# A change to a kernel

A Trainium2 kernel in raw Bass. Each change is traced through the code before it is run; then its result is given, and at the end why.

## The inputs

From the reference program:

~~~python
kernel_name = 'mk_adaln_ffn_d2_seqx_r4_a1afc7'
~~~

The reference program's inputs, by name, type and shape:

~~~text
x: float32 [32, 64, 1024]
cond_128: float32 [32, 128]
fside_S_0: float32 [64]
L0_cond_weight: float32 [64, 16, 9]
L0_cond_c_weight: float32 [64, 128]
L0_ffn_weight: float32 [1024, 1024]
L0_ffn_bias: float32 [1024]
L0_ffn_lora_A: float32 [3, 16, 1024]
L0_ffn_lora_B: float32 [3, 1024, 16]
L0_ffn_lora_start_indices: int32 [4]
L1_cond_W0: float32 [128, 128]
L1_cond_b0: float32 [128]
L1_cond_W1: float32 [128, 128]
L1_cond_b1: float32 [128]
L1_cond_W2: float32 [128, 8]
L1_cond_b2: float32 [8]
L1_cond_weight: float32 [8, 64, 64, 1]
L1_cond_bias_k: float32 [8, 64]
L1_ffn_A: float32 [64, 16, 1024]
L1_ffn_B: float32 [64, 1024, 16]
L1_ffn_Wr: float32 [64, 1024]
~~~

## The kernel

This version passes the check below. Parts that the changes do not touch are left out, as marked.

~~~python
from contextlib import ExitStack
import concourse.bass as bass
from concourse import mybir
F32 = mybir.dt.float32
F32R = mybir.dt.float32r
I32 = mybir.dt.int32
ALU = mybir.AluOpType
ACT = mybir.ActivationFunctionType
AX_X = mybir.AxisListType.X
P = 128
NB, C, L = 32, 64, 1024
GROUPS = 4
GB = NB // GROUPS
NT = GB * C // P
TOK = NT * P
CG, CI, TAPS = 4, 16, 9
PH = 8
Q = L // PH
NCH = L // P
HALF = 512
KR_E, RANK, TOPK = 64, 16, 16
LORA = 3 * 16
FIRST = (("ident", 128), ("cond", 32), ("c_weight", 64), ("fside", 1), ("frow", 64), ("b0", 1), ("b1", 1), ("w2", 8), ("b2", 8))
LATER = (("mix_b", 64), ("batch_row", 32), ("adapter", 1), ("one", 1), ("mix_w", 512))
LORA_LO = 64
LORA_M = LORA_LO + LORA
KC = 8
PIECES = 24
SLOTS = 4
RAWS = 2
ITEMS = 24
QUARTER = TOK // 2
STEPS = 36
RAW = {0: 0, 1: 1, 2: 2, 3: 3, 8: 6, 9: 7, **{n: n - 6 for n in range(14, 22)}, 22: 16, 23: 17, 24: 18, 25: 19,
       32: 22, 33: 23}
RAWS_G = len(RAW)
KEPT = {4: 0, 5: 1, 6: 4, 7: 5, 10: 2, 11: 3, 12: 6, 13: 7,
        26: 14, 27: 15, 28: 8, 29: 9, 30: 12, 31: 13, 34: 10, 35: 11}
RAW_AT = {n: r for r, n in enumerate([*RAW, STEPS, STEPS + 1, STEPS + 2, STEPS + 3])}
S1, S2, S3, S4 = 0, 1, 2, 3
CHUNKS = (4, 5, 6, 7, 0, 1, 2, 3)
LAG = 3
WARM_UP = 12
GATES = 4
NEG = -3.0e38
def adaln_ffn_kernel(nc, conv_x, x, taps, pieces, first_consts, hidden_w, later_consts, lora_a, lora_b,
                     starts, wr, expand, spread, out):
    with ExitStack() as ctx:
        def sb(name, shape, dt=F32):
            return ctx.enter_context(nc.sbuf_tensor(name, shape, dt))
        def sem(name):
            return ctx.enter_context(nc.semaphore(name))
        raw = sb("raw", [P, RAWS, L])
        piece_hi = sb("piece_hi", [P, SLOTS, L], F32R)
        piece_lo = sb("piece_lo", [P, SLOTS, L], F32R)
        x1 = sb("x1", [P, NT, L])
        conv_in = sb("conv_in", [P, GB, CG, Q + 1])
        u_hi = sb("u_hi", [P, NCH, TOK], F32R)
        u_lo = sb("u_lo", [P, NCH, TOK], F32R)
        v_hi = sb("v_hi", [P, NCH, TOK], F32R)
        v_lo = sb("v_lo", [P, NCH, TOK], F32R)
        work = sb("work", [P, NCH, TOK])
        partial = sb("partial", [P, 2, HALF])
        toep = sb("toep", [P, CG, 2, P])
        ones = sb("ones", [P, P])
        cond_bc = sb("cond_bc", [P, GB, C])
        mixb_bc = sb("mixb_bc", [P, GB, C])
        agg = sb("agg", [P, NT, C])
        agg_part = sb("agg_part", [P, NT, C])
        blockdiag = sb("blockdiag", [P, NT, P])
        lora_a_r = sb("lora_a_r", [P, PH, LORA_M], F32R)
        lora_m1 = sb("lora_m1", [P, L], F32R)
        lora_m2 = sb("lora_m2", [P, L], F32R)
# ... lines 74 to 79 left out
        left = sb("left", [P, 2, NT, KR_E])
# ... lines 81 to 95 left out
        def columns(tile, names, name):
            at = 0
            for n, w in names:
                if n == name:
                    return tile[:, at:at + w]
                at += w
# ... lines 102 to 115 left out
        banks = [ctx.enter_context(nc.psum_tensor(f"bank{i}", [P, HALF], F32)) for i in range(8)]
        s_first = sem("s_first")
        s_hidden_w = sem("s_hidden_w")
        s_taps = [sem(f"s_taps{cg}") for cg in range(CG)]
# ... lines 120 to 156 left out
        s_stored = [sem(f"s_stored{i}") for i in range(4)]
        s_f = sem("s_f")
        s_o = sem("s_o")
        s_cond_bc = sem("s_cond_bc")
        s_piece_hi = sem("s_piece_hi")
        s_piece_lo = sem("s_piece_lo")
        s_piece_used = sem("s_piece_used")
        s_convin = [sem(f"s_convin{t}") for t in range(NT)]
        s_conv = sem("s_conv")
        s_lora_h = sem("s_lora_h")
        s_lora_masked = sem("s_lora_masked")
        s_lora_s = sem("s_lora_s")
        s_lora_lo = sem("s_lora_lo")
        s_ffn = sem("s_ffn")
        s_fin = sem("s_fin")
        s_bd = sem("s_bd")
        s_mix = sem("s_mix")
        s_item = sem("s_item")
        s_hi = sem("s_hi")
# ... lines 176 to 189 left out
        gates = nc.dram_tensor("gates", (KR_E, TOK), F32, kind="Internal").ap()
        kept = nc.dram_tensor("kept", (16, 2, P, L), F32, kind="Internal").ap()
        def raw_landed(eng, g, r):
            eng.wait_ge(s_raw[r % RAWS], g * (16 * 10) + 16 * (r // RAWS - 1))
        def step_used(eng, g, n):
            if n < 14:
                eng.wait_ge(s_win, g * 42 + (3 * (n // 2) + (1, 3)[n % 2] - 42))
            elif n < 22:
                eng.wait_ge(s_h, g * NCH + n - 13)
            else:
                eng.wait_ge(s_win, g * 42 + (3 * (n // 2 - 4) + (1, 3)[n % 2] - 42))
        def piece_used(eng, n):
            if 8 <= n < 16:
                eng.wait_ge(s_h, n - 7)
            elif n in (19, 23):
                eng.wait_ge(s_fin, n - 15)
            else:
                eng.wait_ge(s_piece_used, (n if n < 8 else n - 8 - (n > 19)) + 1)
        def won(eng, g, stage, prod, s):
            eng.wait_ge(s_win, g * 42 + (21 * stage + 3 * prod + 2 + s - 42))
        def u_conv(u, b):
            return u[:, :, b * C:(b + 1) * C].rearrange("p j (g o) -> p g j o", g=CG)
        def quarter(th, kh):
            return work[:, 4 * kh:4 * kh + 4, th * QUARTER:(th + 1) * QUARTER]
        def sum_part(part, i):
            return part[:, 2 * i:2 * i + 2, :].rearrange("p a (b c) -> p (a b) c", c=QUARTER)
        def weights(tile, i):
            return tile[:, 2 * i:2 * i + 2, :].rearrange("p a n -> p (a n)")
        def raw_first(n):
            return partial[:, :, :].rearrange("p s n -> p (s n)") if n % 3 == 2 else raw[:, n % 3, :]
        def raw_weights(unit, i):
            if unit == 0:
                return weights(work, i)
            return conv_in[:, :, :, :].rearrange("p b g q -> p (b g q)")[:, i * L:(i + 1) * L]
        def kept_hi(unit, i):
            return weights((v_hi, u_hi, v_hi, u_hi)[unit], i)
        def kept_lo(unit, i):
            return weights((v_lo, u_lo, v_lo, u_lo)[unit], i)
        def load_taps(eng, cg):
            tap, ci = CI, taps.shape[2] * CI
            windows = bass.AP(taps.tensor, taps.offset + cg * CI * ci, [[tap, PH], [ci, CI], [1, 2 * P]])
            eng.dma_start(toep[:, cg].rearrange("r h n -> r (h n)"), windows).then_inc(s_taps[cg], 16)
        def settled(eng):
            eng.sem_inc(s_settled, 1)
        CONV0, MIX0, H0 = 0, 8, 16
        CONV_BANKS = (2, 3, 6, 7, 2, 3, 6, 7)
        FIRST_H_BANKS = (0, 1, 2, 3, 5, 7, 4, 6)
        H_BANKS = (2, 3, 6, 7, 4, 5, 2, 3)
        block = ctx.enter_context(nc.Block())
        @block.sync
        def _(sp):
            def load_raw(r, piece):
                sp.dma_start(raw[:, r % RAWS, :], pieces[piece]).then_inc(s_raw[r % RAWS], 16)
            def load_conv_in(g, t):
                sp.dma_start(conv_in[:, 2 * t:2 * t + 2].rearrange("p b g q -> p (b g q)"),
                             conv_x[bass.ds(g, 1), t].rearrange("a p n -> (a p) n")).then_inc(s_convin[t], 16)
            def load_x(g, th, h):
                cols = slice(h * HALF, (h + 1) * HALF)
                sp.dma_start(x1[:, 2 * th:2 * th + 2, cols],
                             x[g:g + 1, 2 * th:2 * th + 2, :, cols].rearrange("a t p n -> p (a t) n")
                             ).then_inc(s_x[2 * th + h], 16)
            def next_x(g, th, h):
                sp.wait_ge(s_stored[2 * th + h], g * 32 + 32)
                load_x(g + 1, th, h)
            def store(g, t, h, read):
                sp.wait_ge(s_o, g * 22 + read)
                cols = slice(h * HALF, (h + 1) * HALF)
                sp.dma_start(out[bass.ds(g, 1), t, :, cols].rearrange("a p n -> (a p) n"),
                             x1[:, t, cols]).then_inc(s_stored[2 * (t // 2) + h], 16)
            def fetch(g, n):
                step_used(sp, g, n - SLOTS)
                sp.dma_start(piece_hi[:, n % SLOTS, :].bitcast(F32), kept[KEPT[n], 0]).then_inc(s_fetched[n % SLOTS], 16)
                sp.dma_start(piece_lo[:, n % SLOTS, :].bitcast(F32), kept[KEPT[n], 1]).then_inc(s_fetched[n % SLOTS], 16)
            def lo_done(r_lo):
                sp.wait_ge(s_piece_lo, r_lo)
            def cond_bias(g):
                sp.wait_ge(s_item, g * ITEMS + CONV0 + GB)
                sp.dma_start(cond_bc[:, :, :].rearrange("p b c -> p (b c)"),
                             spread[0:1, bass.ds((g + 1) * GB * C, GB * C)].to_broadcast([P, GB * C])
                             ).then_inc(s_cond_bc, 16)
            def mix_bias(g):
                sp.wait_ge(s_item, g * ITEMS + MIX0 + NCH)
                sp.dma_start(mixb_bc[:, :, :].rearrange("p b c -> p (b c)"),
                             spread[1:2, bass.ds((g + 1) * GB * C, GB * C)].to_broadcast([P, GB * C])
                             ).then_inc(s_mixb_bc, 16)
            def first_raw(n):
                sp.dma_start(raw_first(n), pieces[n]).then_inc(s_raw[n % 3], 16)
            def load_weights(unit, i):
                piece = (0, 0, 16, 16)[unit] + (0, 4, 2, 6)[i] + unit % 2
                sp.dma_start(raw_weights(unit, i), pieces[piece]).then_inc(s_comb_in[i], 16)
            def keep_weights(unit, step):
                i = (0, 1, 3, 2)[step]
                at = (0, 0, 8, 8)[unit] + 2 * step + unit % 2
                sp.wait_ge(s_comb_lo, 4 * unit + step + 1)
                sp.dma_start(kept[at, 0], kept_hi(unit, i).bitcast(F32)).then_inc(s_comb[i], 16)
                sp.dma_start(kept[at, 1], kept_lo(unit, i).bitcast(F32)).then_inc(s_comb[i], 16)
            load_conv_in(0, 0)
            load_taps(sp, 1)
# ... lines 288 to 300 left out
            def first_group():
                def next_raw(n):
                    lo_done(n - 2 + (n >= 26))
                    if n < PIECES:
                        first_raw(n)
                    else:
                        load_raw(n, n - PIECES)
                next_raw(3)
                next_raw(4)
                sp.wait_ge(s_lo, CONV0 + GB)
                for i in range(4):
                    load_weights(0, i)
# ... lines 313 to 374 left out
                def next_raw(n):
                    r = RAW_AT[n]
                    lo_done(g * RAWS_G + (3 + r))
                    load_raw(r, RAW[n % STEPS])
# ... lines 379 to 454 left out
        def _(pool):
# ... lines 456 to 461 left out
            def adapters():
                step = 0
                def then(ins, wait=True):
                    nonlocal step
                    ins.then_inc(s_adapter, 1)
                    step += 1
                    if wait:
                        pool.wait_ge(s_adapter, step)
# ... lines 470 to 497 left out
            def onto_diagonal():
                for b in range(2):
                    rows = slice(b * C, (b + 1) * C)
                    pool.tensor_copy(blockdiag[rows, :, rows], agg[rows, :, :]).then_inc(s_bd, 1)
            adapters()
            pool.wait_ge(s_att, 4)
# ... lines 504 to 507 left out
            for g in range(GROUPS):
                pool.wait_ge(s_conv, g * GB + 1)
                onto_diagonal()
                if g < GROUPS - 1:
# ... lines 512 to 519 left out
            def split_raw(g, n):
                r = RAW_AT[n]
                raw_landed(act, g, r)
                act.activation(piece_hi[:, n % SLOTS, :], raw[:, r % RAWS, :], ACT.Copy).then_inc(s_piece_hi, 1)
            def split_hi(g, item, to, of):
                act.wait_ge(s_item, g * ITEMS + item + 1)
                act.activation(to, of, ACT.Copy).then_inc(s_hi, 1)
            def conv_hi(g, b):
                split_hi(g, CONV0 + b, u_conv(u_hi, b), u_conv(work, b))
            def sums_hi(g, at):
                for i, done in ((S1, 1), (S2, 3), (S4, 4), (S3, 4)):
                    act.wait_ge(s_sum, g * 8 - 8 + at + done)
                    of = (quarter(1, 1), quarter(0, 0), quarter(1, 0), quarter(0, 1))[i]
                    act.activation(sum_part(v_hi, i), of, ACT.Copy).then_inc(s_sum_hi, 1)
            def first_product(g, stage, to):
                if stage:
                    act.wait_ge(s_f, g * 24 + 24)
                else:
                    act.wait_ge(s_o, g * 22)
                for s in range(2):
                    won(act, g, stage, 0, s)
                    act.activation(partial[:, s, :], banks[to[s]][:, :], ACT.Copy).then_inc(s_partial, 1)
            def lora_parts(g):
                act.wait_ge(s_lora_masked, g + 1)
                act.activation(lora_s1[0:LORA_M, :], lora_h[0:LORA_M, :], ACT.Identity,
                               bias=ecol[0:LORA_M, 0:1]).then_inc(s_lora_s, 1)
                act.activation(lora_s2[LORA_LO:LORA_M, :], lora_h[0:LORA, :], ACT.Copy).then_inc(s_lora_s, 1)
            def score_out(g, bank):
                act.wait_ge(s_score, g + 1)
                act.activation(score_t[:, :], banks[bank][:, :], ACT.Copy).then_inc(s_score_t, 1)
            def gates_exp(g):
                act.wait_ge(s_topk, 7 * g + 3)
                for t in range(NT):
                    act.activation(expd[:, t, :], left[:, 1, t, :], ACT.Exp,
                                   bias=stat[:, 0, t:t + 1]).then_inc(s_exp, 1)
            def gates_out(g, bank):
                act.wait_ge(s_gate_t, g + 1)
                act.activation(gate_t, banks[bank][0:KR_E, :], ACT.Copy).then_inc(s_gate_hi, 1)
                act.wait_ge(s_gate_hi, g + 1)
                act.dma_start(gates, gate_t).then_inc(s_gates_out, 16)
            def spread_gates(c):
                rows = gates[c * 8:(c + 1) * 8, None, :].to_broadcast([8, RANK, TOK])
                act.dma_start(gate_x[:, c % GATES, :], rows).then_inc(s_gate_x[c % GATES], 16)
            def gated_hi(g, c):
                split_hi(g, H0 + c, u_hi[:, c, :], work[:, c, :])
                if c + GATES < NCH:
                    spread_gates(c + GATES)
            def combined_hi(unit, step):
                i = (0, 1, 3, 2)[step]
                act.wait_ge(s_comb_sum, 4 * unit + step + 1)
                act.activation(kept_hi(unit, i), raw_weights(unit, i), ACT.Copy).then_inc(s_comb_hi, 1)
            def first_group():
                def hidden(n):
                    act.wait_ge(s_p_hid, n + 1)
                    if n == 0:
                        act.wait_ge(s_first, 16)
                    act.activation(hid[:, n, :], banks[0][:, 0:NB], ACT.Gelu, bias=(b0s, b1s)[n]).then_inc(s_hid, 1)
                def spread_first():
                    act.wait_ge(s_p_ctx_bc, 1)
                    act.activation(cond_bc[:, :, :].rearrange("p b c -> p (b c)"), banks[1][:, :],
                                   ACT.Copy).then_inc(s_ctx_bc, 1)
                def biases_out(n, ready, step, done):
                    act.wait_ge(ready, step)
                    act.dma_start(spread[n:n + 1, :].rearrange("a (b c) -> (a b) c", c=C), biases[:, n, :]).then_inc(done, 16)
                def mix_bias():
                    act.wait_ge(s_out_mixb, 16)
                    act.dma_start(mixb_bc[:, :, :].rearrange("p b c -> p (b c)"),
                                  spread[1:2, 0:GB * C].to_broadcast([P, GB * C])).then_inc(s_mixb_bc, 16)
                def logits_exp():
                    act.wait_ge(s_att, 1)
                    act.activation(att[:, 0, :], banks[2][0:NB, 0:KC], ACT.Exp, bias=attstat[:, 0:1],
                                   accum_out=attstat[:, 1:2]).then_inc(s_att_exp, 1)
                def const_hi(n):
                    if n != 2:
                        act.wait_ge((s_lora_a, s_lora_b, None, s_wr)[n], 16)
                    if n == 0:
                        act.wait_ge(s_ones, 4)
                    to, of = ((lora_a_r[:, :, 0:LORA], lora_a_raw), (lora_m1[:, :], lora_b_stage),
                              (lora_m2[0:LORA_LO, :], x1[0:LORA_LO, 1, :]), (wr_r[:, :, 0:KR_E], wr_raw))[n]
                    act.activation(to, of, ACT.Copy).then_inc(s_const_hi, 1)
                def split_first(n):
                    act.wait_ge(s_raw[n % 3], 16 * (n // 3 + 1))
                    if n >= SLOTS:
                        piece_used(act, n - SLOTS)
                    act.activation(piece_hi[:, n % SLOTS, :], raw_first(n), ACT.Copy).then_inc(s_piece_hi, 1)
# ... lines 605 to 675 left out
                def next_split(n):
                    step_used(act, g, n - SLOTS)
                    split_raw(g, n)
# ... lines 679 to 729 left out
        def _(dve):
            dve.wait_ge(s_ones, 4)
            def split_raw(g, n):
                r = RAW_AT[n]
                dve.wait_ge(s_piece_hi, g * RAWS_G + (5 + r))
                dve.tensor_tensor(piece_lo[:, n % SLOTS, :], raw[:, r % RAWS, :],
                                  piece_hi[:, n % SLOTS, :].bitcast(F32), ALU.subtract).then_inc(s_piece_lo, 1)
            def split_lo(g, item, to, of, hi):
                dve.wait_ge(s_hi, g * ITEMS + item + 1)
                dve.tensor_tensor(to, of, hi, ALU.subtract).then_inc(s_lo, 1)
            def conv_item(b, bank):
                bias = cond_bc[:, b:b + 1, :].rearrange("p a (g o) -> p (a g) o", g=CG)
                dve.tensor_tensor(u_conv(work, b),
                                  banks[bank][:, :].rearrange("p (g j o) -> p g j o", g=CG, j=PH),
                                  bias[:, :, None, :].to_broadcast([P, CG, PH, CI]), ALU.add).then_inc(s_item, 1)
            def conv_lo(g, b):
                split_lo(g, CONV0 + b, u_conv(u_lo, b), u_conv(work, b), u_conv(u_hi, b).bitcast(F32))
            def masked(g, bank):
                dve.wait_ge(s_lora_h, g + 1)
                mask = lora_mask[0:LORA_M, bass.ds(g * GB, GB)]
                dve.tensor_tensor(lora_h[0:LORA_M, :].rearrange("p (b c) -> p b c", b=GB),
                                  banks[bank][0:LORA_M, :].rearrange("p (b c) -> p b c", b=GB),
                                  mask[:, :, None].to_broadcast([LORA_M, GB, C]), ALU.mult).then_inc(s_lora_masked, 1)
            def lora_rest(g):
                dve.wait_ge(s_lora_s, 2 * g + 1)
                dve.wait_ge(s_lora_masked, g + 1)
                dve.tensor_tensor(lora_s2[0:LORA, :], lora_h[0:LORA, :], lora_s1[0:LORA, :].bitcast(F32),
                                  ALU.subtract).then_inc(s_lora_lo, 1)
            def add(of, t, h, done):
                half = x1[:, t, h * HALF:(h + 1) * HALF]
                dve.tensor_tensor(half, half, of, ALU.add).then_inc(done, 1)
            def add_partial(bank, s, done):
                dve.tensor_tensor(partial[:, s, :], partial[:, s, :], banks[bank][:, :], ALU.add).then_inc(done, 1)
            def mix_item(g, i, c, bank):
                dve.wait_ge(s_mix, g * NCH + i + 1)
                dve.tensor_tensor(work[:, c, :], banks[bank][:, :], mixb_bc[:, :, :].rearrange("p b c -> p (b c)"),
                                  ALU.add).then_inc(s_item, 1)
            def mix_lo(g, i, c):
                split_lo(g, MIX0 + i, v_lo[:, c, :], work[:, c, :], v_hi[:, c, :].bitcast(F32))
# ... lines 769 to 810 left out
            def gated(g, c, bank):
                dve.wait_ge(s_h, g * NCH + c + 1)
                dve.wait_ge(s_gate_x[c % GATES], g * (16 * NCH // GATES) + 16 * (c // GATES + 1))
                dve.tensor_tensor(work[:, c, :], banks[bank][:, :], gate_x[:, c % GATES, :], ALU.mult).then_inc(s_item, 1)
            def gated_lo(g, c):
                split_lo(g, H0 + c, u_lo[:, c, :], work[:, c, :], u_hi[:, c, :].bitcast(F32))
# ... lines 817 to 829 left out
            def combined_lo(unit, step):
                i = (0, 1, 3, 2)[step]
                dve.wait_ge(s_comb_hi, 4 * unit + step + 1)
                dve.tensor_tensor(kept_lo(unit, i), raw_weights(unit, i), kept_hi(unit, i).bitcast(F32),
                                  ALU.subtract).then_inc(s_comb_lo, 1)
            def first_group():
                def context():
                    dve.wait_ge(s_first, 16)
                    dve.wait_ge(s_p_ctx, 1)
                    dve.tensor_scalar(ctx_t[0:C, :], banks[3][0:C, 0:GB], fs[0:C], None, ALU.add).then_inc(s_ctx, 1)
                    dve.wait_ge(s_ctx, 1)
                    dve.tensor_tensor(diag, ident[0:C, None, 0:C].to_broadcast([C, GB, C]),
                                      ctx_t[0:C, :, None].to_broadcast([C, GB, C]), ALU.mult).then_inc(s_ctx, 1)
                def rest_of_context():
                    dve.wait_ge(s_p_ctx, 2)
                    dve.tensor_copy(biases[:, 0, :], banks[2][0:NB, 0:C]).then_inc(s_ctx, 1)
                def softmax_max():
                    dve.wait_ge(s_p_logit, 1)
                    dve.tensor_reduce(attstat[:, 0:1], banks[2][0:NB, 0:KC], AX_X, ALU.max, negate=True).then_inc(s_att, 1)
                def softmax():
                    dve.wait_ge(s_att_exp, 1)
                    dve.reciprocal(attstat[:, 2:3], attstat[:, 1:2]).then_inc(s_att, 1)
                    dve.wait_ge(s_att, 2)
                    dve.tensor_scalar(att[:, 1, :], att[:, 0, :], attstat[:, 2:3], None, ALU.mult).then_inc(s_att, 1)
                    dve.wait_ge(s_att, 3)
                    dve.tensor_tensor(att_diag[0:NB], ident[0:NB, 0:NB, None].to_broadcast([NB, NB, KC]),
                                      att[:, 1, None, :].to_broadcast([NB, NB, KC]), ALU.mult).then_inc(s_mixb, 1)
                def mix_weights():
                    dve.wait_ge(s_p_att, 1)
                    dve.tensor_copy(att_t[0:KC, :], banks[6][0:KC, 0:NB]).then_inc(s_mixb, 1)
                    dve.wait_ge(s_p_att, 2)
                    both = banks[5][:, 0:NB * KC].rearrange("p (t b k) -> p t b k", b=2, k=KC)
                    dve.tensor_copy(att_pair[0:C], both[0:C, :, 0, :])
                    dve.tensor_copy(att_pair[C:P], both[C:P, :, 1, :]).then_inc(s_att, 1)
                def mix_bias():
                    dve.wait_ge(s_p_att, 3)
                    dve.tensor_copy(biases[:, 1, :], banks[4][0:NB, 0:C]).then_inc(s_mixb, 1)
                def const_lo(n):
                    dve.wait_ge(s_const_hi, (1, 2, 4)[n])
                    to, of, hi = ((lora_a_r[:, :, LORA_LO:LORA_M], lora_a_raw, lora_a_r[:, :, 0:LORA]),
                                  (lora_m2[LORA_LO:P, :], x1[LORA_LO:P, 1, :], lora_m1[LORA_LO:P, :]),
                                  (wr_r[:, :, KR_E:P], wr_raw, wr_r[:, :, 0:KR_E]))[n]
                    dve.tensor_tensor(to, of, hi.bitcast(F32), ALU.subtract).then_inc(s_const_lo, 1)
                def split_first(n):
                    dve.wait_ge(s_piece_hi, n + 1)
                    dve.tensor_tensor(piece_lo[:, n % SLOTS, :], raw_first(n),
                                      piece_hi[:, n % SLOTS, :].bitcast(F32), ALU.subtract).then_inc(s_piece_lo, 1)
                for b in range(GB):
                    if b == 0:
                        context()
                    dve.wait_ge(s_conv, b + 1)
                    if b == 0:
                        dve.wait_ge(s_ctx_bc, 1)
# ... lines 883 to 978 left out
            def group(g, last):
                def sums(at):
                    step = g * 8 - 8 + at
                    dve.tensor_tensor(quarter(1, 1), quarter(1, 0), quarter(1, 1), ALU.add).then_inc(s_sum, 1)
                    dve.tensor_tensor(quarter(1, 0), quarter(0, 0), quarter(1, 0), ALU.subtract).then_inc(s_sum, 1)
                    dve.wait_ge(s_sum, step + 2)
                    dve.tensor_tensor(quarter(0, 0), quarter(1, 1), quarter(0, 0), ALU.subtract).then_inc(s_sum, 1)
                    dve.wait_ge(s_sum, step + 3)
                    dve.tensor_tensor(quarter(0, 1), quarter(0, 1), quarter(0, 0), ALU.subtract).then_inc(s_sum, 1)
                def sum_lo(at, i):
                    done = (1, 2, 4, 3)[i]
                    dve.wait_ge(s_sum_hi, g * 8 - 8 + at + done)
                    of = (quarter(1, 1), quarter(0, 0), quarter(1, 0), quarter(0, 1))[i]
                    dve.tensor_tensor(sum_part(v_lo, i), of, sum_part(v_hi, i).bitcast(F32),
                                      ALU.subtract).then_inc(s_sum_lo, 1)
                def first_product(stage, s):
                    dve.wait_ge(s_partial, g * 4 + (2 * stage + s - 3))
                def read(done, step):
                    dve.wait_ge(done, g * (24 if done is s_f else 22) + step)
                def ffn_done(step):
                    dve.wait_ge(s_ffn, g * 8 + step)
                def x_loaded(th, h):
                    dve.wait_ge(s_x[2 * th + h], g * 16 + 16)
                dve.wait_ge(s_cond_bc, g * 16)
                dve.wait_ge(s_lo, g * ITEMS)
                if g > 1:
                    dve.wait_ge(s_sum_lo, g * 8 - 8)
                for b in range(GB):
                    dve.wait_ge(s_conv, g * GB + b + 1)
                    conv_item(b, CONV_BANKS[b])
                    if b:
                        conv_lo(g, b - 1)
                    if b == 1:
                        split_raw(g, 3)
                conv_lo(g, GB - 1)
                dve.wait_ge(s_lo, g * ITEMS + CONV0 + GB)
                sums(0)
                x_loaded(0, 0)
# ... lines 1017 to 1077 left out
                for n in range(17, 22):
                    split_raw(g, n)
                dve.wait_ge(s_lo, g * ITEMS + H0)
                for c in range(0, 6, 2):
                    gated(g, c, H_BANKS[c])
# ... lines 1083 to 1096 left out
                split_raw(g, 25)
                dve.wait_ge(s_lo, g * ITEMS + ITEMS)
                sums(4)
                for s in range(2):
# ... lines 1101 to 1154 left out
        def _(pe):
            pe.wait_ge(s_ones, 1)
            for _ in range(WARM_UP):
                pe.matmul(banks[7][:, 0:P], ones[:, :], ones[:, :], start=True, stop=True)
            def product(to, left_hi, left_lo, right_hi, right_lo, first, last):
                pe.matmul(to, left_hi, right_hi, start=first, stop=False)
                pe.matmul(to, left_hi, right_lo, start=False, stop=False)
                return pe.matmul(to, left_lo, right_hi, start=False, stop=last)
            def split_done(g, item):
                pe.wait_ge(s_lo, g * ITEMS + item + 1)
            def columns_piece(n, c):
                return (piece_hi[:, n % SLOTS, c * HALF:(c + 1) * HALF], piece_lo[:, n % SLOTS, c * HALF:(c + 1) * HALF])
            def conv(b, bank, cg):
                for h in range(2):
                    mm = pe.matmul(banks[bank][:, cg * P:(cg + 1) * P], conv_in[:, b, cg, h:h + Q],
                                   toep[:, cg, 1 - h, :], start=(h == 0), stop=(h == 1))
                return mm
            def lora_first(g, bank):
                for k in range(NCH):
                    for part in (u_hi, u_lo):
                        mm = pe.matmul(banks[bank][0:LORA_M, :], lora_a_r[:, k, :], part[:, k, :],
                                       start=(k == 0 and part is u_hi), stop=(k == NCH - 1 and part is u_lo))
                mm.then_inc(s_lora_h, 1)
            def lora_second(h, t, bank, start):
                pe.matmul(banks[bank][:, :], lora_s1[0:LORA_M, t * P:(t + 1) * P],
                          lora_m1[0:LORA_M, h * HALF:(h + 1) * HALF], start=start, stop=False)
                pe.matmul(banks[bank][:, :], lora_s2[0:LORA_M + 1, t * P:(t + 1) * P],
                          lora_m2[0:LORA_M + 1, h * HALF:(h + 1) * HALF], start=False,
                          stop=True).then_inc(s_ffn, 1)
            def mix(c, bank):
                for t in range(NT):
                    mm = pe.matmul(banks[bank][:, t * P:(t + 1) * P], x1[:, t, c * P:(c + 1) * P],
                                   blockdiag[:, t, :], start=True, stop=True)
                mm.then_inc(s_mix, 1)
            def score(g, i, c, bank):
                split_done(g, MIX0 + i)
                pe.matmul(banks[bank][:, :], wr_r[:, c, :], v_hi[:, c, :], start=(i == 0), stop=False)
                mm = pe.matmul(banks[bank][:, :], wr_r[:, c, :], v_lo[:, c, :], start=False, stop=(i == NCH - 1))
                if i == NCH - 1:
                    mm.then_inc(s_score, 1)
            def h_part(c, n, bank, ks, order):
                for k in ks:
                    cols = slice(k * P, (k + 1) * P)
                    mm = product(banks[bank][:, :], piece_hi[:, n % SLOTS, cols], piece_lo[:, n % SLOTS, cols],
                                 v_hi[:, k, :], v_lo[:, k, :], k == order[0], k == order[-1])
                if ks[-1] == order[-1]:
                    mm.then_inc(s_h, 1)
            def score_transposed(g, bank):
                pe.wait_ge(s_score_t, g + 1)
                for t in range(NT):
                    mm = pe.transpose(banks[bank][:, t * P:(t + 1) * P], score_t[:, t * P:(t + 1) * P], ident)
                mm.then_inc(s_score_n, 1)
            def gate_transposed(g, bank):
                for t in range(NT):
                    pe.wait_ge(s_gate, g * NT + t + 1)
                    settled(pe)
                    mm = pe.transpose(banks[bank][0:KR_E, t * P:(t + 1) * P], gate[:, t, :], ident)
                mm.then_inc(s_gate_t, 1)
            def first_group():
                def context():
                    pe.wait_ge(s_first, 16)
                    pe.matmul(banks[3][0:C, 0:GB], cw_t, cond_t[:, 0:GB], start=True, stop=True).then_inc(s_p_ctx, 1)
                def hidden(n):
                    if n == 0:
                        pe.wait_ge(s_hidden_w, 16)
                    if n:
                        pe.wait_ge(s_hid, 1)
                    pe.matmul(banks[0][:, 0:NB], (w0s, w1s)[n], (cond_t, hid[:, 0, :])[n], start=True,
                              stop=True).then_inc(s_p_hid, 1)
                def rest_of_context():
                    pe.matmul(banks[2][0:NB, 0:C], cond_t, cw_t, start=True, stop=False)
                    pe.matmul(banks[2][0:NB, 0:C], ones[0:1, 0:NB], frow[0:1, :], start=False,
                              stop=True).then_inc(s_p_ctx, 1)
                def logits():
                    pe.wait_ge(s_hid, 2)
                    pe.wait_ge(s_ctx, 3)
                    pe.matmul(banks[2][0:NB, 0:KC], hid[:, 1, :], w2s, start=True, stop=False)
                    pe.matmul(banks[2][0:NB, 0:KC], ones[0:1, 0:NB], b2s[0:1, :], start=False,
                              stop=True).then_inc(s_p_logit, 1)
                def mix_weights():
                    pe.wait_ge(s_mixb, 1)
                    pe.wait_ge(s_item, CONV0 + 7)
                    pe.transpose(banks[6][0:KC, 0:NB], att[:, 1, :], ident[0:NB, 0:NB]).then_inc(s_p_att, 1)
                    pe.matmul(banks[5][:, 0:NB * KC], ones[0:NB, :], att_diag[0:NB].rearrange("p b k -> p (b k)"),
                              start=True, stop=True).then_inc(s_p_att, 1)
                def mix_bias():
                    pe.wait_ge(s_mixb, 2)
                    pe.wait_ge(s_later, 16)
                    pe.wait_ge(s_item, CONV0 + 5)
                    pe.matmul(banks[4][0:NB, 0:C], att_t[0:KC, :], mixb[0:KC, :], start=True, stop=True).then_inc(s_p_att, 1)
                def piece_ready(n):
                    pe.wait_ge(s_piece_lo, n + 1)
                def ffn_piece(n):
                    h, j = n // 4, n % 4
                    piece_ready(n)
                    for t in range(NT):
                        if n == 0:
                            split_done(0, CONV0 + 2 * t + 1)
                        for c in range(2):
                            k = 2 * j + c
                            mm = product(banks[4 * h + t][:, :], u_hi[:, k, t * P:(t + 1) * P],
                                         u_lo[:, k, t * P:(t + 1) * P], *columns_piece(n, c), k == 0, False)
                        if t == NT - 1:
                            mm.then_inc(s_piece_used, 1)
                        if j == 3:
                            if t == 0:
                                pe.wait_ge(s_lora_s, 2)
                                pe.wait_ge(s_lora_lo, 1)
                                if h == 0:
                                    pe.wait_ge(s_const_hi, 3)
                                    pe.wait_ge(s_const_lo, 2)
                            lora_second(h, t, 4 * h + t, False)
                order = tuple(range(NCH))
                def h_of(c, ks):
                    if ks[0] == 0:
                        piece_ready(8 + c)
                        if c == 7:
                            pe.wait_ge(s_gate_hi, 1)
                    h_part(c, 8 + c, FIRST_H_BANKS[c], ks, order)
                for b in range(GB):
                    if b % 2 == 0:
                        pe.wait_ge(s_convin[b // 2], 16)
                    if b >= 4:
                        pe.wait_ge(s_item, CONV0 + b - 3)
                    for cg in range(CG):
                        if b == 0:
                            pe.wait_ge(s_taps[cg], 16)
                        mm = conv(b, 4 + b % 4, cg)
                    mm.then_inc(s_conv, 1)
                    if b == 0:
                        context()
                        hidden(0)
                    if b == 1:
                        pe.wait_ge(s_ctx, 2)
                        pe.matmul(banks[1][:, :], ones[0:C, :], diag.rearrange("p b c -> p (b c)"), start=True,
                                  stop=True).then_inc(s_p_ctx_bc, 1)
                        rest_of_context()
                    if b == 2:
# ... lines 1293 to 1309 left out
                for i in range(NCH + LAG):
                    if i < NCH:
# ... lines 1312 to 1316 left out
                        if i >= 3:
                            pe.wait_ge(s_item, MIX0 + i - 2)
                        mix(i, 1 + i % 3)
                    if i >= LAG:
# ... lines 1321 to 1332 left out
                for n in range(16, PIECES):
                    h, j = (n - 16) // 4, n % 4
                    piece_ready(n)
                    if n == 16:
                        pe.wait_ge(s_item, H0 + 4)
                    if h == 0:
                        split_done(0, H0 + 2 * j + 1)
                    for t in range(NT):
# ... lines 1341 to 1344 left out
                        if j < 3 and t == NT - 1:
                            mm.then_inc(s_piece_used, 1)
                        if j == 3:
                            mm.then_inc(s_fin, 1)
            def group(g):
                def raw_ready(n):
                    pe.wait_ge(s_piece_lo, g * RAWS_G + (5 + RAW_AT[n]))
                def fetched(n):
                    mine = [m for m in KEPT if m % SLOTS == n % SLOTS]
                    pe.wait_ge(s_fetched[n % SLOTS], g * (32 * len(mine)) + 32 * (mine.index(n) + 1 - len(mine)))
                def block_of(th, kh):
                    return lambda part, k, s: part[:, 4 * kh + k, (2 * th + s) * P:(2 * th + s + 1) * P]
                def sum_of(i):
                    return lambda part, k, s: part[:, 2 * i + k // 2, (2 * (k % 2) + s) * P:(2 * (k % 2) + s + 1) * P]
                def winograd(n, to, hi, lo, rows, stop):
                    for j in range(2):
                        if n + j in RAW:
                            raw_ready(n + j)
                        else:
                            fetched(n + j)
                        for s in range(2):
                            for c in range(2):
                                k = 2 * j + c
                                mm = product(banks[to[s]][:, :], rows(hi, k, s), rows(lo, k, s),
                                             *columns_piece(n + j, c), k == 0, stop and k == 3)
                            if j or s:
                                mm.then_inc(s_win, 1)
                def sum_ready(step):
                    pe.wait_ge(s_sum_lo, g * 8 + (step - 8))
                for b in range(GB):
                    if b % 2 == 0:
                        pe.wait_ge(s_convin[b // 2], g * 16 + 16)
                    if b == 0:
                        pe.wait_ge(s_o, g * 22 - 12)
                    if b == 2:
                        pe.wait_ge(s_o, g * 22 - 8)
                    if b >= 4:
                        pe.wait_ge(s_item, g * ITEMS + CONV0 + b - 3)
                    for cg in range(CG):
                        mm = conv(b, CONV_BANKS[b], cg)
                    mm.then_inc(s_conv, 1)
                split_done(g, CONV0 + 3)
                pe.wait_ge(s_o, g * 22 - 6)
                winograd(0, (4, 5), u_hi, u_lo, block_of(0, 0), True)
                pe.wait_ge(s_item, g * ITEMS + CONV0 + 8)
                winograd(2, (6, 7), u_hi, u_lo, block_of(0, 1), False)
                split_done(g, CONV0 + 7)
                pe.wait_ge(s_o, g * 22)
                lora_first(g, 0)
                sum_ready(1)
# ... lines 1395 to 1417 left out
                def h_of(c, ks):
                    if ks[0] == 0 and c:
                        raw_ready(14 + c)
                    if c >= 6 and ks[0] == 0:
                        pe.wait_ge(s_item, g * ITEMS + H0 + c - 5)
                    h_part(c, 14 + c, H_BANKS[c], ks, CHUNKS if c == 0 else range(NCH))
                for i in range(NCH + LAG):
                    if i < NCH:
# ... lines 1426 to 1430 left out
                        if i >= 3:
                            pe.wait_ge(s_item, g * ITEMS + MIX0 + i - 2)
                        mix(CHUNKS[i], (6, 7, 4)[i % 3])
                    if i >= LAG:
# ... lines 1435 to 1445 left out
                split_done(g, H0 + 3)
                pe.wait_ge(s_item, g * ITEMS + H0 + 4)
                winograd(22, (6, 7), u_hi, u_lo, block_of(0, 0), True)
                split_done(g, H0 + 7)
# ... lines 1450 to 1452 left out
                sum_ready(5)
                pe.wait_ge(s_item, g * ITEMS + ITEMS)
                winograd(28, (2, 3), v_hi, v_lo, sum_of(S1), True)
                sum_ready(6)
# ... lines 1457 to 1467 left out
def kernel(x, cond_128, fside_S_0, L0_cond_weight, L0_cond_c_weight, L0_ffn_weight, L0_ffn_bias,
# ... lines 1469 to 1475 left out
    conv_x = padded.reshape(GROUPS, NT, 2, CG, CI, Q + 1, PH).transpose(0, 1, 6, 4, 2, 3, 5)[:, :, ::-1]
    taps = np.asarray(L0_cond_weight).reshape(CG, CI, CI, TAPS).transpose(0, 2, 3, 1)[:, :, ::-1, :]
    taps = np.pad(taps, ((0, 0), (0, 0), (PH - 1, PH - 1), (0, 0)))
# ... lines 1479 to 1483 left out
    rows = np.arange(P)
    adapter = (rows % LORA_LO) // RANK
    def side_by_side(names, parts):
        for (name, width), part in zip(names, parts, strict=True):
            assert part.shape[1] == width, name
        return np.concatenate([np.pad(v, ((0, P - v.shape[0]), (0, 0))) for v in parts], axis=1)
# ... lines 1490 to 1493 left out
    arrays = {
# ... lines 1495 to 1504 left out
        "later_consts": side_by_side(LATER, [
            np.asarray(L1_cond_bias_k), np.tile(np.arange(NB, dtype=np.float32), (P, 1)),
# ... lines 1507 to 1512 left out
        "expand": np.tile(np.repeat(np.eye(KR_E, dtype=np.float32), RANK, axis=1), (2, 1)),
# ... lines 1514 to 1516 left out
    for name, v in arrays.items():
        arrays[name] = v = np.ascontiguousarray(v)
        aps[name] = nc.dram_tensor(name, v.shape, mybir.dt.from_np(v.dtype), kind="ExternalInput").ap()
    out = nc.dram_tensor("out", (GROUPS, NT, P, L), F32, kind="ExternalOutput").ap()
    spread = nc.dram_tensor("spread", (2, NB * C), F32, kind="Internal").ap()
# ... lines 1522 to 1525 left out
~~~

## The check

Each version is built for the chip and then run in the instruction-level simulator with its race detector on. The run must end, and the outputs must be finite and agree with the reference within bounds. A version can fail by a data race, a semaphore race, a deadlock, NaN or inf, wrong values, a read of memory that it has not written, or a refusal by the build. The simulator fills memory that was never written with NaN and refuses most reads of bytes that still belong to an earlier tile.

## Change 1, to the kernel above

~~~diff
--- before.py
+++ after.py
@@ -54,14 +54,14 @@
         piece_hi = sb("piece_hi", [P, SLOTS, L], F32R)
         piece_lo = sb("piece_lo", [P, SLOTS, L], F32R)
         x1 = sb("x1", [P, NT, L])
-        conv_in = sb("conv_in", [P, GB, CG, Q + 1])
+        conv_in = sb("conv_in", [P, GB * CG * (Q + 1) + 1])
         u_hi = sb("u_hi", [P, NCH, TOK], F32R)
         u_lo = sb("u_lo", [P, NCH, TOK], F32R)
         v_hi = sb("v_hi", [P, NCH, TOK], F32R)
         v_lo = sb("v_lo", [P, NCH, TOK], F32R)
         work = sb("work", [P, NCH, TOK])
         partial = sb("partial", [P, 2, HALF])
-        toep = sb("toep", [P, CG, 2, P])
+        toep = sb("toep", [P, CG, 2 * P])
         ones = sb("ones", [P, P])
         cond_bc = sb("cond_bc", [P, GB, C])
         mixb_bc = sb("mixb_bc", [P, GB, C])
@@ -220,15 +220,19 @@
         def raw_weights(unit, i):
             if unit == 0:
                 return weights(work, i)
-            return conv_in[:, :, :, :].rearrange("p b g q -> p (b g q)")[:, i * L:(i + 1) * L]
+            return conv_in[:, i * L:(i + 1) * L]
         def kept_hi(unit, i):
             return weights((v_hi, u_hi, v_hi, u_hi)[unit], i)
         def kept_lo(unit, i):
             return weights((v_lo, u_lo, v_lo, u_lo)[unit], i)
+        def half_rows(half):
+            return slice(half * (P // 2), (half + 1) * (P // 2))
         def load_taps(eng, cg):
             tap, ci = CI, taps.shape[2] * CI
-            windows = bass.AP(taps.tensor, taps.offset + cg * CI * ci, [[tap, PH], [ci, CI], [1, 2 * P]])
-            eng.dma_start(toep[:, cg].rearrange("r h n -> r (h n)"), windows).then_inc(s_taps[cg], 16)
+            for half in range(2):
+                windows = bass.AP(taps.tensor, taps.offset + cg * CI * ci + half * (PH // 2) * tap + (1 - half) * C,
+                                  [[tap, PH // 2], [ci, CI], [1, 3 * C]])
+                eng.dma_start(toep[half_rows(half), cg, half * C:(half + 3) * C], windows).then_inc(s_taps[cg], 16)
         def settled(eng):
             eng.sem_inc(s_settled, 1)
         CONV0, MIX0, H0 = 0, 8, 16
@@ -241,8 +245,11 @@
             def load_raw(r, piece):
                 sp.dma_start(raw[:, r % RAWS, :], pieces[piece]).then_inc(s_raw[r % RAWS], 16)
             def load_conv_in(g, t):
-                sp.dma_start(conv_in[:, 2 * t:2 * t + 2].rearrange("p b g q -> p (b g q)"),
-                             conv_x[bass.ds(g, 1), t].rearrange("a p n -> (a p) n")).then_inc(s_convin[t], 16)
+                width = 2 * CG * (Q + 1)
+                for half in range(2):
+                    at = t * width + 1 - half
+                    sp.dma_start(conv_in[half_rows(half), at:at + width],
+                                 conv_x[g, t, half_rows(half), :]).then_inc(s_convin[t], 16)
             def load_x(g, th, h):
                 cols = slice(h * HALF, (h + 1) * HALF)
                 sp.dma_start(x1[:, 2 * th:2 * th + 2, cols],
@@ -1164,11 +1171,20 @@
                 pe.wait_ge(s_lo, g * ITEMS + item + 1)
             def columns_piece(n, c):
                 return (piece_hi[:, n % SLOTS, c * HALF:(c + 1) * HALF], piece_lo[:, n % SLOTS, c * HALF:(c + 1) * HALF])
-            def conv(b, bank, cg):
-                for h in range(2):
-                    mm = pe.matmul(banks[bank][:, cg * P:(cg + 1) * P], conv_in[:, b, cg, h:h + Q],
-                                   toep[:, cg, 1 - h, :], start=(h == 0), stop=(h == 1))
-                return mm
+            def conv_middle(b, bank, cg):
+                at = (b * CG + cg) * (Q + 1) + 1
+                pe.matmul(banks[bank][:, cg * P:(cg + 1) * P], conv_in[:, at:at + Q], toep[:, cg, C:3 * C],
+                          start=(cg == 0), stop=False, skip_group_check=True)
+            def conv_left(b, bank, cg):
+                at = (b * CG + cg) * (Q + 1)
+                rows = half_rows(1)
+                return pe.matmul(banks[bank][:, cg * P:cg * P + C], conv_in[rows, at:at + Q],
+                                 toep[rows, cg, 3 * C:4 * C], start=False, stop=(cg == CG - 1), skip_group_check=True)
+            def conv_right(b, bank, cg):
+                at = (b * CG + cg) * (Q + 1) + 2
+                rows = half_rows(0)
+                return pe.matmul(banks[bank][:, cg * P + C:(cg + 1) * P], conv_in[rows, at:at + Q],
+                                 toep[rows, cg, 0:C], start=False, stop=(cg == CG - 1), skip_group_check=True)
             def lora_first(g, bank):
                 for k in range(NCH):
                     for part in (u_hi, u_lo):
@@ -1244,6 +1260,10 @@
                     pe.matmul(banks[4][0:NB, 0:C], att_t[0:KC, :], mixb[0:KC, :], start=True, stop=True).then_inc(s_p_att, 1)
                 def piece_ready(n):
                     pe.wait_ge(s_piece_lo, n + 1)
+                def last_right():
+                    for cg in range(CG):
+                        mm = conv_right(GB - 1, 4 + (GB - 1) % 4, cg)
+                    mm.then_inc(s_conv, 1)
                 def ffn_piece(n):
                     h, j = n // 4, n % 4
                     piece_ready(n)
@@ -1256,6 +1276,8 @@
                                          u_lo[:, k, t * P:(t + 1) * P], *columns_piece(n, c), k == 0, False)
                         if t == NT - 1:
                             mm.then_inc(s_piece_used, 1)
+                        if n == 0 and t == 0:
+                            last_right()
                         if j == 3:
                             if t == 0:
                                 pe.wait_ge(s_lora_s, 2)
@@ -1273,14 +1295,19 @@
                     h_part(c, 8 + c, FIRST_H_BANKS[c], ks, order)
                 for b in range(GB):
                     if b % 2 == 0:
-                        pe.wait_ge(s_convin[b // 2], 16)
+                        pe.wait_ge(s_convin[b // 2], 32)
                     if b >= 4:
                         pe.wait_ge(s_item, CONV0 + b - 3)
                     for cg in range(CG):
                         if b == 0:
-                            pe.wait_ge(s_taps[cg], 16)
-                        mm = conv(b, 4 + b % 4, cg)
-                    mm.then_inc(s_conv, 1)
+                            pe.wait_ge(s_taps[cg], 32)
+                        conv_middle(b, 4 + b % 4, cg)
+                    for cg in range(CG):
+                        conv_left(b, 4 + b % 4, cg)
+                        if b:
+                            mm = conv_right(b - 1, 4 + (b - 1) % 4, cg)
+                    if b:
+                        mm.then_inc(s_conv, 1)
                     if b == 0:
                         context()
                         hidden(0)
@@ -1371,18 +1398,27 @@
                                 mm.then_inc(s_win, 1)
                 def sum_ready(step):
                     pe.wait_ge(s_sum_lo, g * 8 + (step - 8))
-                for b in range(GB):
-                    if b % 2 == 0:
-                        pe.wait_ge(s_convin[b // 2], g * 16 + 16)
-                    if b == 0:
-                        pe.wait_ge(s_o, g * 22 - 12)
-                    if b == 2:
-                        pe.wait_ge(s_o, g * 22 - 8)
-                    if b >= 4:
-                        pe.wait_ge(s_item, g * ITEMS + CONV0 + b - 3)
-                    for cg in range(CG):
-                        mm = conv(b, CONV_BANKS[b], cg)
-                    mm.then_inc(s_conv, 1)
+                for four in range(0, GB, 4):
+                    for b in range(four, four + 4):
+                        if b % 2 == 0:
+                            pe.wait_ge(s_convin[b // 2], g * 32 + 32)
+                        if b == 0:
+                            pe.wait_ge(s_o, g * 22 - 12)
+                        if b == 2:
+                            pe.wait_ge(s_o, g * 22 - 8)
+                        if b >= 4:
+                            pe.wait_ge(s_item, g * ITEMS + CONV0 + b - 3)
+                        for cg in range(CG):
+                            conv_middle(b, CONV_BANKS[b], cg)
+                    for b in (four, four + 2):
+                        for cg in range(CG):
+                            conv_left(b, CONV_BANKS[b], cg)
+                            conv_right(b + 1, CONV_BANKS[b + 1], cg)
+                    for b in (four, four + 2):
+                        for cg in range(CG):
+                            left = conv_left(b + 1, CONV_BANKS[b + 1], cg)
+                            right = conv_right(b, CONV_BANKS[b], cg)
+                        right.then_inc(s_conv, 2)
                 split_done(g, CONV0 + 3)
                 pe.wait_ge(s_o, g * 22 - 6)
                 winograd(0, (4, 5), u_hi, u_lo, block_of(0, 0), True)
~~~

### Trace

1. Hunks in order.
- `conv_in` becomes flat, [P, 8·4·129+1 = 4129]; `toep` becomes [P, 4, 256].
- `raw_weights` slices flat `conv_in`; `half_rows` is new; `load_taps` issues two DMAs, `s_taps[cg]` +32.
- `load_conv_in` issues two DMAs of width 1032, half 0 shifted one column, `s_convin[t]` +32.
- `conv` splits into `conv_middle` (128 rows), `conv_left` (rows 64:128), `conv_right` (rows 0:64).
- `last_right` is new, bank 7, `s_conv` +1.
- `ffn_piece` calls `last_right` at n=0, t=0.
- First-group loop: waits become 32; `s_conv` for batch b-1 is raised in trip b.
- `group` loop: wait `g * 32 + 32`; batches in fours; `right.then_inc(s_conv, 2)`.

2. Space and bounds. `conv_in` grows 4 bytes per partition, `toep` is unchanged. `raw_weights` reaches column 4096 < 4129. The last `conv_right` (b=7, cg=3) has at = 31·129+2 = 4001 and ends at 4129, the tile's end exactly.

3. Coverage of `conv_in`. Half 0 is written at t·1032+1 onward, columns 1..4128; half 1 at columns 0..4127. With base = (b·4+cg)·129, half 0 holds q at base+1+q and half 1 at base+q. `conv_middle` reads base+1..base+128: q=0..127 in half 0 (old h=0), q=1..128 in half 1 (old h=1). `conv_left` reads half 1 at q=0..127 (h=0); `conv_right` reads half 0 at base+2.., q=1..128 (h=1). Column 0 of half 0 and column 4128 of half 1 are never read by a conv. All reads stay within the block of t = b//2.

4. Coverage and values of `toep`. The padded taps hold 23 taps, ci = 368. Old row r had r·16+n at column n; h=0 used columns 128..255, h=1 used 0..127.
- Half 0: offset 64, destination 0..191, so column c holds r·16+64+c. Middle reads c=64+m: r·16+128+m, the old h=0. Right reads c=m': r·16+64+m', the old h=1 for outputs 64..127. The dropped term, h=1 at outputs 0..63 for r<4, reaches tap index at most 3+3=6, inside the 7 zero taps.
- Half 1: destination 64..255, column c holds r·16+c-64, r=4..7. Middle gives r·16+m, the old h=1. Left reads 192..255: r·16+128+m', the old h=0 for outputs 0..63. The dropped term starts at tap index 4+8+4=16, the trailing zeros.
The sums match the old ones, and unwritten `toep` columns are not read.

5. Load semaphores. Each pair of DMAs shares one semaphore and PE waits for the full 32 (or `g * 32 + 32`), which needs both to land. The waits before `load_conv_in` of later groups are left out and unchanged.

6. PSUM flags. Only cg=0 of `conv_middle` has start=True. The Trainium skill, PSUM — Partial Sum Buffer, states that this clears the written bits of the whole bank on the quadrants written, and later matmuls overwrite where the bit is clear. M=128 covers four quadrants; cg=1..3 overwrite their own columns, left and right accumulate. No second start hits the same bank between them in the printed lines: `context` uses bank 3, `hidden` bank 0, the ffn product at t=0 bank 0.

7. Row tiles. Do two different row tiles write one bank close together? Left (rows 64:128) and right (rows 0:64) are neighbours always on different banks: first group 4+b%4 against 4+(b-1)%4; later groups 2/3, 6/7. In `group`, four=0: phase two writes left into 2, right into 3, then left into 6, right into 7; phase three writes left into 3, right into 2. Bank 3 gets right(1), then eight matmuls later left(1), with no semaphore. Bank 7 likewise gets right(3), then left(3) eight matmuls later. The same skill page warns that different row tiles may not write one bank at the same time and that software must keep them apart. The spacing and in-order matmul completion make overlap unlikely, but no wait closes it: a possible bank conflict.

8. `s_conv` in `group`. four=0: +2 after left(1), right(0); batch 0 has middle, left (phase two), right; batch 1 has middle, right (phase two), left just before. The Trainium skill, TensorE: Matmul & The Clock Gate, states matmuls complete in program order, so one increment on the last covers both. Values go g·8+2, +4, +6, +8. DVE waits `g * GB + b + 1`; odd values are passed over by one increment of 2, a single instruction. Pool's `s_conv, g * GB + 1` is met the same way. For four=4: b=4 waits `s_item` +1 (item 0), through b=7 waiting item 3, all needing at most `s_conv` g·8+4, which PE has already issued. No cycle.

9. `s_conv` in the first group. Trip b raises the count to b (batch b-1). DVE at b=0 runs `context` (needs `s_p_ctx` 1, issued in trip 0), then waits `s_conv` 1, raised in trip 1 before `s_ctx` 2 is waited on. Trip 4 waits item 0, needing `s_conv` 1 and `s_ctx_bc` 1, from trip 1. Trip 7 waits `s_item` 4, item 3, needing `s_conv` 4 from trip 4. `mix_bias` waits `CONV0 + 5` (item 4, `s_conv` 5, trip 5); `mix_weights` waits `CONV0 + 7` (item 6, `s_conv` 7, trip 7). Their call sites are left out (lines 1293 to 1309); item 6 already required trip 6 to be finished.

10. The eighth increment. It now comes from `last_right`, after `piece_ready(0)` (`s_piece_lo` 1) and `split_done(0, 1)` (`s_lo` 2). Does DVE raise `s_piece_lo` 1 before it waits `s_conv` 8? The position of `split_first(0)` lies in the omitted DVE lines. The printed `group` places `split_raw` inside its conv loop at b==1, and SP runs `next_raw(3)` (`lo_done(1)`) and `next_raw(4)` (`lo_done(2)`) ahead of `s_lo` 8; neither fixes the position. `s_lo` 2 needs items 0 and 1. At t=3, `split_done(0, 7)` comes after `last_right`, so that wait is satisfiable. If `mix_weights` precedes `ffn_piece(0)`, its wait on item 6 needs `s_conv` 7 and it writes banks 6 and 5, whose items 6 and 5 are read by then; `mix_bias` writes bank 4 after item 4. Bank 7 stays with batch 7. A PE wait on item 7 before `ffn_piece(0)` would hang; none is printed. `s_mixb` 1 depends on DVE's omitted order too.

11. Release of `conv_in`. `raw_weights` overwrites it for later units; SP's printed `s_lo` 8 follows item 7, hence `last_right`. `cond_bias` waits `s_item` +8, equally after all conv reads.

12. Operands. Stationary [64,128] and moving [64,64] both start at partition 64 or 0, outputs at PSUM partition 0, within one bank; fp32 as before. `conv_x[g, t, rows, :]` takes Python integers, since SP's `GROUPS` loop is unrolled.

13. Weighing. No fault is certain on the printed lines. Possible ones, by order met: a hang around the delayed eighth increment (step 10), then a row-tile bank conflict (step 7). The riskiest new access is DVE's read of bank b+1 after a +2; `right.then_inc(s_conv, 2)` on the last matmul closes it. The forecast is a pass.

Verdict before the run: it passes the check (chance of passing: 66 in 100).

### Result

The version failed with a data race.

~~~text
PsumBankConflict: PSUM bank conflict (core 0): PE WRITE(bank4) and the earlier PE WRITE(bank4) both use PSUM bank 4, partitions 0-31, and nothing orders them: the earlier instruction is PE instruction #20 and engine PE is only synchronized with PE instructions through #0. PSUM collision: two Tensor Engine matmuls from different row tiles (stationary operands at SBUF partitions 64 and 0, tiling mode 64x128) write the same PSUM bank quadrant (partitions 0-127 and 0-127) without ordering. The PE array runs different row tiles of one tiling mode concurrently; on trn2 this is NRT error 1004 (PSUM_COLLISION) at 4 or more fp32 columns per matmul and silently wrong sums at 1-2 columns.
Prior Instruction I-2836 :  PE Matmult out=[dt.float32@bank4_set+384:[[512, 128], [1, 64]]] in=[dt.float32@toep_set+66496:[[1024, 64], [1, 64]], dt.float32@conv_in_set+264643:[[4129, 64], [1, 128]]] start_tensor_calc=False stop_tensor_calc=True tile_size=(64, 128) tile_position=(64, 0) 
Current Instruction I-2846 :  PE Matmult out=[dt.float32@bank4_set+64:[[512, 128], [1, 64]]] in=[dt.float32@toep_set:[[1024, 64], [1, 64]], dt.float32@conv_in_set+2:[[4129, 64], [1, 128]]] start_tensor_calc=False stop_tensor_calc=False tile_size=(64, 128) tile_position=(0, 0) 
~~~

## Trying a fix

Step 7 found this row-tile fault. The message's bank 4 pair is batch 0's last `conv_left` (+384, partition 64) and trip 1's first `conv_right` (+64, partition 0), likewise without a wait. Each left/right change on one bank, in both groups and `last_right`, needs a PE completion wait.

~~~diff
--- before.py
+++ after.py
@@ -164,4 +164,5 @@
         s_convin = [sem(f"s_convin{t}") for t in range(NT)]
         s_conv = sem("s_conv")
+        s_side = sem("s_side")
         s_lora_h = sem("s_lora_h")
         s_lora_masked = sem("s_lora_masked")
@@ -1262,4 +1263,5 @@
                     pe.wait_ge(s_piece_lo, n + 1)
                 def last_right():
+                    pe.wait_ge(s_side, GB)
                     for cg in range(CG):
                         mm = conv_right(GB - 1, 4 + (GB - 1) % 4, cg)
@@ -1303,6 +1305,10 @@
                             pe.wait_ge(s_taps[cg], 32)
                         conv_middle(b, 4 + b % 4, cg)
+                    if b:
+                        pe.wait_ge(s_side, b)
                     for cg in range(CG):
-                        conv_left(b, 4 + b % 4, cg)
+                        side = conv_left(b, 4 + b % 4, cg)
+                        if cg == CG - 1:
+                            side.then_inc(s_side, 1)
                         if b:
                             mm = conv_right(b - 1, 4 + (b - 1) % 4, cg)
@@ -1414,6 +1420,8 @@
                         for cg in range(CG):
                             conv_left(b, CONV_BANKS[b], cg)
-                            conv_right(b + 1, CONV_BANKS[b + 1], cg)
+                            side = conv_right(b + 1, CONV_BANKS[b + 1], cg)
+                        side.then_inc(s_side, 1)
                     for b in (four, four + 2):
+                        pe.wait_ge(s_side, g * 4 + (b // 2 + 5))
                         for cg in range(CG):
                             left = conv_left(b + 1, CONV_BANKS[b + 1], cg)
~~~

The first group raises `s_side` to 8, one per `conv_left` batch, and each later group adds 4. At g=1 the waits are 9 to 12, each reachable from matmuls already issued. In-order matmul completion lets one increment cover both sides of a pair. Neighbouring left and right matmuls keep different banks. The remaining risks are one more semaphore and a hang hidden in the left-out calls around the delayed `s_conv` count; both look smaller than the case for passing. Chance of passing: 80 in 100.

The patched version passed the check.

The pass bears out the missing order, and the +2 on `s_conv` stands. It was not run on a chip. The patch cures the fault and keeps the split matmuls. It orders the left and right matmuls of one bank, whose missing order was the fault. In the first group it also holds back `conv_left(b, ...)`, which writes another bank and did not need that wait. The waits in `group` and `last_right` were not tested alone, so their need is not proven by the run.

## Why change 1 failed

The rule comes from the message and from the Trainium skill, PSUM — Partial Sum Buffer: different row tiles may not write one bank at the same time, and software must synchronise them. The old `conv` used all 128 rows, so it had no second row tile.

The skill reports error 1004 or wrong sums when such writes overlap. Whether they overlap across seven matmuls, four of them full-array middles, was not run on a chip.

The trace in hindsight. Step 7 raised the right hazard and then discounted it: "The spacing and in-order matmul completion make overlap unlikely, but no wait closes it". Distance in the queue is not ordering, and in-order completion does not exclude concurrent execution.

It named this kind of fault but not the bank 4 pair of the message, so the try's "Step 7 found this row-tile fault" says too much. For the first group it compared only neighbours, "4+b%4 against 4+(b-1)%4". It never followed bank 4 from `conv_left` in trip 0 to `conv_right` in trip 1, where the printed loop had no wait on a PE increment. So step 13's "No fault is certain on the printed lines" was false.

The hang ranked first was not met, and step 13's order was wrong: the bank conflict comes in trip 1 of the first group, long before the eighth increment. The patched version keeps `last_right` in `ffn_piece`, adds a wait there and ends without a hang. It also closes step 7's banks 3 and 7, and banks 2 and 6, which step 7 did not flag: each of these gets a left in phase two and a right in phase three. It keeps `right.then_inc(s_conv, 2)`, which step 8 judged sound.

To carry over. When a change splits a matmul into partition halves that write the same quadrants of one PSUM bank, follow each bank across loop trips. Between the writes of the two row tiles, look for a PE wait that follows the completion of the earlier matmul, directly or through another engine, or for an explicit PE drain; intervening matmuls do not count as either.
